# A change to a kernel

A Trainium2 kernel in Tile for eight cores. Each change is traced through the code before it is run; then its result is given, and at the end why.

## The inputs

From the reference program:

~~~python
kernel_name = 'mk_prb_d2_jaxref_r8_b97779'
~~~

The reference program's inputs, by name, type and shape, before any split over the cores:

~~~text
L0_attn_x: bfloat16 [2, 1024, 256]
L0_attn_Wq: bfloat16 [256, 256]
L0_attn_Wk: bfloat16 [256, 256]
L0_attn_Wv: bfloat16 [256, 256]
L0_attn_Wp: bfloat16 [256, 256]
L0_attn_bp: bfloat16 [256]
L0_ffn_W_fc: bfloat16 [1024, 256]
L0_ffn_W_proj: bfloat16 [256, 1024]
L1_attn_wq_a: bfloat16 [192, 256]
L1_attn_q_a_ln_w: bfloat16 [192]
L1_attn_wq_b: bfloat16 [3072, 192]
L1_attn_wkv_a: bfloat16 [128, 256]
L1_attn_kv_a_ln_w: bfloat16 [64]
L1_attn_wkv_b: bfloat16 [4096, 64]
L1_attn_wo: bfloat16 [256, 2048]
L1_ffn_w1: bfloat16 [704, 256]
L1_ffn_w2: bfloat16 [704, 256]
L1_ffn_w3: bfloat16 [256, 704]
~~~

## The kernel

This version passes the check below. Parts that the changes do not touch are left out, as marked.

~~~python
import numpy as np
import ml_dtypes
import concourse.bass as bass
from concourse import mybir, masks
CORES = ("core_a", "core_b", "hbm")
G = [list(range(8))]
L0_SHIFT = 50.0
L1_SHIFT = 0.0
RSUM_LO, RSUM_HI = 1e-35, 1e31
MASKED = -3e38
NEVER = -1e30
QK_SCALE = 192.0 ** -0.5
F32_EPS = 1.1920929e-07
def input_shard_spec():
    return {
        "L0_attn_x": (None, CORES, None),
        "L0_attn_Wp": (None, None),
        "L0_ffn_W_fc": (CORES, None),
        "L0_ffn_W_proj": (None, CORES),
        "L1_attn_wq_a": (CORES, None),
        "L1_attn_wkv_a": (CORES, None),
        "L1_attn_wq_b": (CORES, None),
# ... lines 23 to 28 left out
def rope_tables():
    inv = 1.0 / 10000.0 ** (np.arange(0, 64, 2, dtype=np.float32) / 64)
    f = np.arange(1024, dtype=np.float32)[:, None] * inv[None, :]
    emb = np.concatenate([f, f], axis=-1)
    return np.cos(emb), np.sin(emb)
def core_table():
# ... lines 35 to 37 left out
    for r in range(8):
        pos = 128 * (ji // 16) + 16 * r + ji % 16
        tab[r, :, 0:128] = np.tile(cos[pos].T, (2, 1))
        tab[r, :, 128:256] = np.tile(sin[pos].T, (2, 1))
        tab[r, :, 256:320] = cos[pos]
        s = sin[pos].copy()
        s[:, :32] *= -1.0
        tab[r, :, 320:384] = s
# ... lines 46 to 52 left out
def perm_table():
    m = np.zeros((64, 128), np.float32)
    for d in range(32):
        m[2 * d, d] = 1.0
        m[2 * d + 1, 32 + d] = 1.0
        m[2 * d + 1, 64 + d] = -1.0
        m[2 * d, 96 + d] = 1.0
    return m.astype(ml_dtypes.bfloat16)
def kernel(tc, ins, outs):
    nc = tc.nc
    dt = mybir.dt.bfloat16
    f32 = mybir.dt.float32
    A = mybir.ActivationFunctionType
    ALU = mybir.AluOpType
    AX = mybir.AxisListType
    out = outs[0]
    V, S, P, T = nc.vector, nc.scalar, nc.gpsimd, nc.tensor
# ... lines 70 to 73 left out
    with tc.sbuf_pool(name="sb", bufs=1) as sb, tc.sbuf_pool(name="wk", bufs=2) as wk, \
# ... lines 75 to 78 left out
        def tile(shape, name, dtype=dt):
            if name not in made:
                made[name] = sb.tile(shape, dtype, name=name)
            return made[name]
        def gps(shape, dtype=f32):
            return psG.tile(shape, dtype, name="g")
        def bcast(dst, src, pattern, kind="repeat", **kw):
            with tc.collective(replica_groups=G, shared_outs=[dst], sems=1) as cc:
                inc = cc.remote_dma_broadcast_einops(dst, src, remote_sem=cc.sems[0], **{kind: pattern}, **kw)
                cc.wait_inc(cc.sems[0], inc, acquire=[dst])
        def load(eng, shape, name, src):
            t = tile(shape, name)
            eng.dma_start(out=t[:], in_=src)
            return t
        wqkv = tile([128, 3, 2, 256], "wqkv")
        def load_w(eng, i, n):
            eng.dma_start(out=wqkv[:, i], in_=ins["L0_attn_" + n].rearrange("(c p) e -> p c e", p=128))
        wqb = ins["L1_attn_wq_b"].rearrange("(h d) r -> d h r", d=192)
        x_own = load(nc.sync, [128, 2, 256], "x_own", ins["L0_attn_x"].rearrange("b p e -> p b e"))
        ident = load(S, [128, 128], "ident", tab_d[0, :, 530:658])
        load_w(S, 0, "Wk")
        load_w(nc.sync, 1, "Wq")
        load_w(nc.sync, 2, "Wv")
        wfp = tile([128, 512], "wfp")
        nc.sync.dma_start(out=wfp[:, 0:256], in_=ins["L0_ffn_W_fc"][:, :])
        nc.sync.dma_start(out=wfp[:, 256:512].rearrange("p (c e) -> p c e", c=2), in_=ins["L0_ffn_W_proj"].rearrange("(c p) e -> p c e", p=128))
        wo = load(nc.sync, [128, 2, 256], "wo", ins["L1_attn_wo"].rearrange("(c p) e -> p c e", p=128))
        wkvb = load(nc.sync, [128, 2, 2, 64], "wkvb", ins["L1_attn_wkv_b"].rearrange("(h k d) c -> d h k c", h=2, d=128))
# ... lines 107 to 129 left out
        heater = [psA.tile([128, 512], f32, name="acc")]
        quiet = []
        def heat(n, spare=None):
            for _ in range(0 if quiet else n):
                T.matmul(heater[0][:] if spare is None else spare[:, 0], hot[:, 0:128], hot[:], start=True, stop=True)
        heat(5)
        shift0 = tile([128, 1], "shift0", f32)
        V.memset(shift0[:], -L0_SHIFT)
        sh1 = tile([128, 1], "sh1", f32)
        V.memset(sh1[:], -L1_SHIFT)
        warm = tile([128, 1], "warm", f32)
        S.preload_act_table_set("natural_log_exp_and_others")
        vtk = tile([128, 2, 16, 32], "vtk")
        Vt = tile([128, 8, 4, 32], "Vt")
        packD = tile([128, 1024], "packD")
        packC = tile([128, 192], "packC")
        def rsqrt(out_, in_):
            P.tensor_tensor(out_, in_, negh[0:in_.shape[0], 0:in_.shape[1]], ALU.pow)
        def ln_stats(x, nm):
            st = tile([128, 2, 6], nm + "st", f32)
            mv = tile([128, 2, 2], nm + "mv", f32)
            rs = tile([128, 2], nm + "rs", f32)
            for b in range(2):
                V.bn_stats(st[:, b], x[:, b])
            for b in range(2):
                V.bn_aggr(mv[:, b], st[:, b])
            V.tensor_scalar(rs[:], mv[:, :, 1], 1e-5, None, ALU.add)
            rsqrt(rs[:], rs[:])
            return mv, rs
        def ln_apply(x, y, mv, rs):
            for b in range(2):
                V.tensor_scalar(y[:, b], x[:, b], mv[:, b, 0:1], rs[:, b:b + 1], ALU.subtract, ALU.mult)
        def layernorm(x, y, nm):
            ln_apply(x, y, *ln_stats(x, nm))
        def transpose2(y, yT):
            ps = gps([128, 2, 256], dt)
            for kc in range(2):
                for b in range(2):
                    T.transpose(ps[:, kc, 128 * b:128 * b + 128], y[:, b, 128 * kc:128 * kc + 128], ident[:])
            V.tensor_copy(yT[:], ps[:])
        xm = tile([128, 2, 256], "xm")
        bcast(xm[:].rearrange("p b e -> p (b e)"), x_own[:].rearrange("p b e -> p (b e)"), "R (S i) f -> S (R i) f", "rearrange")
        wq = tile([128, 512], "wq")
        packA = tile([128, 512], "packA")
        allA = tile([128, 8, 512], "allA")
        gsum = tile([128, 4], "gsum", f32)
        gall = tile([128, 8, 4], "gall", f32)
        packB = tile([128, 80], "packB")
        allB = tile([128, 8, 2, 40], "allB")
        allD = tile([128, 8, 1024], "allD")
        allC1 = tile([128, 4, 8, 88], "allC1")
        allC2 = tile([128, 8, 6, 32], "allC2")
        wpT = tile([128, 2, 256], "wpT")
        woT = tile([128, 2, 256], "woT")
        xnm = tile([128, 2, 256], "xnm")
        xnmT = tile([128, 2, 256], "xnmT")
        h2 = tile([128, 8, 256], "h2")
        x1 = tile([128, 2, 256], "x1", f32)
        x1b = tile([128, 2, 256], "x1b", f32)
        def ternary(w, n, q, nm):
            sc = tile([128, n], nm + "sc", f32)
            scb = tile([128, n], nm + "scb")
            th = tile([128, 2, n], nm + "th")
            g = tile([128, 3, 64 * n], nm + "g")
            wv = w.rearrange("p (n k) -> p n k", k=64)
            b3 = [128, n, 64]
            gv = g[:].rearrange("p t (n k) -> p t n k", k=64)
            V.tensor_reduce(sc[:], wv, axis=AX.X, op=ALU.add, apply_absolute_value=True)
            V.tensor_scalar(scb[:], sc[:], 1.0 / 64, None, ALU.mult)
            V.tensor_scalar(scb[:], scb[:], 1e-8, None, ALU.max)
            V.tensor_scalar(th[:, 0], scb[:], 0.5, None, ALU.mult)
            V.tensor_scalar(th[:, 1], scb[:], -0.5, None, ALU.mult)
            V.tensor_tensor(gv[:, 0], wv, th[:, 0].unsqueeze(2).to_broadcast(b3), ALU.is_gt)
            V.tensor_tensor(gv[:, 1], wv, th[:, 1].unsqueeze(2).to_broadcast(b3), ALU.is_lt)
            V.tensor_tensor(gv[:, 2], gv[:, 0], gv[:, 1], ALU.subtract)
            V.tensor_tensor(q.rearrange("p (n k) -> p n k", k=64), gv[:, 2], scb[:].unsqueeze(2).to_broadcast(b3), ALU.mult)
        def transposed(dst, blocks, eng):
            ps = gps([128, 2, 256], dt)
            for kc in range(2):
                for o in range(2):
                    T.transpose(ps[:, kc, 128 * o:128 * o + 128], blocks(kc, o), ident[:])
            if eng is S:
                S.activation(dst, ps[:], A.Copy)
            else:
                V.tensor_copy(dst, ps[:])
        xT0 = tile([128, 2, 256], "xT0")
        transposed(xT0[:], lambda kc, o: x_own[:, o, 128 * kc:128 * kc + 128], V)
        mv0, rs0 = ln_stats(x_own, "ln0")
        heat(1)
        wT = tile([128, 2, 3, 256], "wT")
        def weightT(i):
            transposed(wT[:, :, i], lambda kc, o: wqkv[:, i, o, 128 * kc:128 * kc + 128], S)
        P.memset(vtk[:], 1.0)
        P.memset(packD[:, 256:1024], 0.0)
        P.memset(packC[:], 0.0)
        kvo = tile([128, 8, 2, 65], "kvo")
        P.memset(kvo[:, :, :, 64:65], 1.0)
        okc = tile([128, 2], "okc", f32)
        onecol = tile([128, 1], "onecol", f32)
        V.memset(onecol[:], 1.0)
        def count_safe(col, sums, tmp):
            V.tensor_scalar(tmp, sums, RSUM_LO, None, ALU.is_ge)
            V.scalar_tensor_tensor(tmp, sums, RSUM_HI, tmp, ALU.is_le, ALU.mult, accum_out=okc[:, col:col + 1])
        weightT(0)
        weightT(1)
        pkq = psS.tile([128, 2, 512], f32, name="S")
        pcs = psS.tile([128, 2, 512], f32, name="S")
        cs = tile([128, 3, 256], "cs")
        for kc in range(2):
            T.matmul(pcs[:, 0], ones[:], wT[:, kc, 0:2], start=(kc == 0), stop=(kc == 1))
        S.activation(cs[:, 0:2], pcs[:, 0].rearrange("p (k o) -> p k o", k=2), A.Copy)
        for b in range(2):
            for kc in range(2):
                T.matmul(pkq[:, b], xT0[:, kc, 128 * b:128 * b + 128], wT[:, kc, 0:2], start=(kc == 0), stop=(kc == 1))
        weightT(2)
        nmr = tile([128, 2], "nmr", f32)
        V.scalar_tensor_tensor(nmr[:], mv0[:, :, 0], -1.0, rs0[:], ALU.mult, ALU.mult)
        tb = tile([128, 2, 3, 256], "tb")
        kf = tile([128, 2, 16, 16], "kf", f32)
        ktk = tile([128, 2, 16, 32], "ktk")
        qtk = tile([128, 2, 16, 32], "qtk")
        def j16(ap):
            return ap.rearrange("p (j d) -> p j d", d=16)
        def centred(dst, src, b, i):
            V.scalar_tensor_tensor(dst, j16(src), rs0[:, b:b + 1], j16(tb[:, b, i]), ALU.mult, ALU.add)
        for b in range(2):
            V.tensor_scalar(tb[:, b, 0:2], cs[:, 0:2], nmr[:, b:b + 1], None, ALU.mult)
            centred(kf[:, b], pkq[:, b, 0:256], b, 0)
            S.activation(ktk[:, b, :, 0:16], kf[:, b], A.Copy)
            P.tensor_tensor(ktk[:, b, :, 16:32], kf[:, b], ktk[:, b, :, 0:16], ALU.subtract)
            centred(qtk[:, b, :, 0:16], pkq[:, b, 256:512], b, 1)
            S.activation(qtk[:, b, :, 16:32], qtk[:, b, :, 0:16], A.Copy)
        pv = psA.tile([128, 2, 256], f32, name="acc")
        pcv = gps([128, 256])
        for kc in range(2):
            T.matmul(pcv[:], ones[:], wT[:, kc, 2], start=(kc == 0), stop=(kc == 1))
        S.activation(cs[:, 2], pcv[:], A.Copy)
        for b in range(2):
            for kc in range(2):
                T.matmul(pv[:, b], xT0[:, kc, 128 * b:128 * b + 128], wT[:, kc, 2], start=(kc == 0), stop=(kc == 1))
        QT = tile([128, 1024], "QT")
        KT = tile([128, 1024], "KT")
        VT = tile([128, 1024], "VT")
        def heads(src, dst, j0, j1, copy, wide=False):
            ps = psS.tile([128, 2, 16, 64], dt, name="S")[:, 0] if wide else gps([128, 16, 64], dt)[:]
            for b in range(2):
                for j in range(j0, j1):
                    for hh in range(2):
                        h = 2 * b + hh
                        T.transpose(ps[32 * h:32 * h + 32, j - j0], src[64 * hh:64 * hh + 64, b, j, :],
                                    ident[64 * hh:64 * hh + 64, 64 * hh:64 * hh + 64])
            copy(dst[:].rearrange("p (t j) -> p j t", j=16)[:, j0:j1], ps[:, 0:j1 - j0])
        qwf = tile([96, 2], "qwf", f32)
        P.tensor_copy(qwf[:], qw[:])
        def prep_out():
            transposed(woT[:], lambda hd, oc: wo[:, oc, 128 * hd:128 * hd + 128], S)
            ps = gps([128, 2, 40], dt)
            for k in range(2):
                T.transpose(ps[:, k], wqkva[:, 128 * k:128 * k + 128], ident[0:40, 0:40])
            S.activation(packB[:], ps[:].rearrange("p k m -> p (k m)"), A.Copy)
        def prep_q(ck):
            ps = gps([96, 384])
            for hd in range(2):
                T.matmul(ps[:, 64 - 64 * hd:128 - 64 * hd], wqbn[:, hd, 96 * ck:96 * ck + 96], wkvb[:, hd, 0, :], start=True, stop=True)
            for hd in range(2):
                T.matmul(ps[:, 128:384].rearrange("p (k h c) -> p k h c", k=2, h=2)[:, :, hd, :],
                         wqbp[:, hd, 96 * ck:96 * ck + 96], perm[:].rearrange("p (k c) -> p k c", k=2), start=True, stop=True)
            S.activation(packD[0:96, 256 + 384 * ck:256 + 384 * ck + 384], ps[:], A.Copy, scale=qwf[:, ck:ck + 1])
        ln1 = ln_stats(xm, "ln1")
        prep_out()
        heads(qtk, QT, 0, 16, S.copy, True)
        heads(ktk, KT, 0, 8, V.tensor_copy, True)
        heads(ktk, KT, 8, 16, V.tensor_copy)
        prep_q(0)
        def bg_vtk(b):
            V.tensor_scalar(tb[:, b, 2], cs[:, 2], nmr[:, b:b + 1], None, ALU.mult)
            centred(vtk[:, b, :, 0:16], pv[:, b], b, 2)
        def bg_VT():
            heads(vtk, VT, 0, 8, S.copy)
            heads(vtk, VT, 8, 16, V.tensor_copy)
        def bg_Vt():
            for half in range(2):
                ps = gps([128, 4, 128], dt)
                for k in range(4):
                    T.transpose(ps[:, k], VT[:, 512 * half + 128 * k:512 * half + 128 * k + 128], ident[:])
                V.tensor_copy(Vt[:, 4 * half:4 * half + 4].rearrange("p k h d -> p k (h d)"), ps[:])
        def bg_packA():
            ps = gps([128, 4, 128], dt)
            for k in range(2):
                T.transpose(ps[:, k], wq[:, 128 * k:128 * k + 128], ident[:])
                T.transpose(ps[:, 2 + k], wq[:, 256 + 128 * k:384 + 128 * k], ident[:])
            V.tensor_copy(packA[:], ps[:].rearrange("p a b -> p (a b)"))
        def bg_wcomb():
            ps = gps([128, 256])
            for hd in range(2):
                T.matmul(ps[64 * hd:64 * hd + 64, :], wkvb[:, hd, 1, :], woT[:, hd, :], start=True, stop=True)
            S.activation(packD[:, 0:256], ps[:], A.Copy)
        gather = tc.collective(replica_groups=G, shared_outs=[allB[:], allA[:], allD[:], gall[:]], sems=4)
        cc = gather.__enter__()
        def share(k, dst, src):
            inc = cc.remote_dma_broadcast_einops(dst, src, remote_sem=cc.sems[k], repeat="R p f -> S p R f")
            cc.wait_inc(cc.sems[k], inc, acquire=[dst])
        w12q = tile([88, 2, 256], "w12q")
        w12g = tile([88, 2, 256], "w12g")
        w3q = tile([32, 704], "w3q")
        w3g = tile([32, 704], "w3g")
# ... lines 336 to 338 left out
        ones32 = tile([128, 128], "ones32", f32)
        fr = tile([128, 2], "fr", f32)
        hold = {}
        def bg_gsum():
            V.memset(gsum[:], 0.0)
            V.memset(ones32[:], 1.0)
            V.tensor_reduce(gsum[0:88, 0:2], w12[:], axis=AX.X, op=ALU.add, apply_absolute_value=True)
            V.tensor_reduce(gsum[0:32, 2:3], w3[:], axis=AX.X, op=ALU.add, apply_absolute_value=True)
        def bg_share():
            share(2, allA[:], packA[:])
            share(0, allB[:].rearrange("p r k m -> p r (k m)"), packB[:])
            share(1, allD[:], packD[:])
        def bg_share2():
            share(3, gall[:], gsum[:])
            gather.__exit__(None, None, None)
        def bg_wpT():
            transposed(wpT[:], lambda kc, oc: wp[:, oc, 128 * kc:128 * kc + 128], V)
        def bg_gs1():
            V.tensor_reduce(gs1[:], gall[:].rearrange("p r k -> p k r"), axis=AX.X, op=ALU.add)
        def bg_gth():
            ps = gps([128, 4])
            T.matmul(ps[:], ones32[:], gs1[:], start=True, stop=True)
            V.tensor_scalar(gth[:, 0], ps[:, 0:3], 1.0 / (704 * 256), 1e-8, ALU.mult, ALU.add)
            V.tensor_scalar(gth[:, 1], gth[:, 0], -0.5, None, ALU.mult)
            V.tensor_scalar(gth[:, 0], gth[:, 0], 0.5, None, ALU.mult)
        def bg_w12():
            for i in range(2):
                V.tensor_scalar(w12g[:, i], w12[:, i], gth[0:88, 1, i:i + 1], None, ALU.is_lt)
                V.scalar_tensor_tensor(w12q[:, i], w12[:, i], gth[0:88, 0, i:i + 1], w12g[:, i], ALU.is_gt, ALU.subtract)
        def bg_w3():
            V.tensor_scalar(w3g[:], w3[:], gth[0:32, 1, 2:3], 0.5, ALU.is_lt, ALU.mult)
            V.tensor_scalar(w3q[:], w3[:], gth[0:32, 0, 2:3], 0.5, ALU.is_gt, ALU.mult)
            V.tensor_tensor(w3q[:], w3q[:], w3g[:], ALU.subtract)
        def bg_packW():
            ps = gps([128, 352], dt)
            for i in range(2):
                for kc in range(2):
                    T.transpose(ps[:, 176 * i + 88 * kc:176 * i + 88 * kc + 88], w12q[:, i, 128 * kc:128 * kc + 128], ident[0:88, 0:88])
            V.tensor_copy(packW[:].rearrange("p k m -> p (k m)"), ps[:])
        def bg_packC():
            ps = gps([128, 192], dt)
            for k in range(6):
                n = 128 if k < 5 else 64
                T.transpose(ps[0:n, 32 * k:32 * k + 32], w3q[:, 128 * k:128 * k + n], ident[0:32, 0:32])
            V.tensor_copy(packC[:, 0:160], ps[:, 0:160])
            V.tensor_copy(packC[0:64, 160:192], ps[0:64, 160:192])
        def bg_shareC():
            with tc.collective(replica_groups=G, shared_outs=[allC1[:], allC2[:]], sems=1) as cc:
                inc = 0
                for k in range(4):
                    inc += cc.remote_dma_broadcast_einops(allC1[:, k], packW[:, k], remote_sem=cc.sems[0], repeat="R p f -> S p R f")
                inc += cc.remote_dma_broadcast_einops(allC2[:].rearrange("p r k m -> p r (k m)"), packC[:], remote_sem=cc.sems[0], repeat="R p f -> S p R f")
                cc.wait_inc(cc.sems[0], inc, acquire=[allC1[:], allC2[:]])
        def bg_hid(r2):
            ps = gps([128, 2, 256])
            for u in range(2):
                r = 2 * r2 + u
                for kc in range(2):
                    T.matmul(ps[:, u], allA[:, r, 128 * kc:128 * kc + 128], xnmT[:, kc, :], start=(kc == 0), stop=(kc == 1))
            sl = slice(2 * r2, 2 * r2 + 2)
            hr = wk.tile([128, 2, 256], dt, name="hr")
            V.tensor_scalar(hr[:], ps[:], 0.0, None, ALU.max)
            V.tensor_tensor(h2[:, sl], hr[:], hr[:], ALU.mult)
        def bg_gram():
            ps = gps([128, 2, 128])
            for b in range(2):
                for r in range(8):
                    hb = h2[:, r, 128 * b:128 * b + 128]
                    T.matmul(ps[:, b], hb, hb, start=(r == 0), stop=(r == 7))
            gj = tile([128, 128], "gj", f32)
            for b in range(2):
                V.scalar_tensor_tensor(gj[:], ps[:, b], 1.0 / 1024, ident[:], ALU.mult, ALU.mult, accum_out=fr[:, b:b + 1])
            V.tensor_scalar(fr[:], fr[:], F32_EPS, None, ALU.add)
            rsqrt(fr[:], fr[:])
        def bg_proj(b):
            ps = gps([128, 256])
            hold.setdefault("proj", []).append(ps)
            for r in range(8):
                T.matmul(ps[:], h2[:, r, 128 * b:128 * b + 128], allA[:, r, 256:512], start=(r == 0), stop=(r == 7))
        xb = tile([128, 2, 256], "xb", f32)
        def bg_bias():
            P.tensor_tensor(xb[:], xm[:], bp[:].unsqueeze(1).to_broadcast([128, 2, 256]), ALU.add)
        def bg_x1(b):
            V.scalar_tensor_tensor(x1b[:, b], hold["proj"][b][:], fr[:, b:b + 1], xb[:, b], ALU.mult, ALU.add)
        ctxS = tile([128, 8, 128], "ctxS")
        steps = [(c, kb) for c in range(2) for kb in range(4 * c + 4)]
        accs = {}
        ptiles = {}
        def scores0(s, hp):
            c, kb = steps[s]
            o = max(0, 128 * kb - 512 * c)
            n = 512 - o
            diag = kb >= 4 * c
            if hp == 0:
                ptiles[s] = pt.tile([128, 4, 512], dt, name="p")
            p = ptiles[s]
            st = psS.tile([128, 2, 512], f32, name="S")
            for u in range(2):
                h = 2 * hp + u
                T.matmul(st[:, u, 0:n], KT[32 * h:32 * h + 32, 128 * kb:128 * kb + 128],
                         QT[32 * h:32 * h + 32, 512 * c + o:512 * c + 512], start=True, stop=not diag)
            if diag:
                for u in range(2):
                    T.matmul(st[:, u, 0:128], ident[:], tri[:], start=False, stop=True)
            S.activation(p[:, 2 * hp:2 * hp + 2, 0:n], st[:, :, 0:n], A.Exp, bias=shift0[:], scale=0.25)
        def values0(s):
            c, kb = steps[s]
            o = max(0, 128 * kb - 512 * c)
            n = 512 - o
            if kb == 0:
                accs[c] = psA.tile([128, 512], f32, name="acc")
# ... lines 450 to 454 left out
            if kb == 4 * c + 3:
                (S.copy if c else V.tensor_copy)(ctxS[:, :, 64 * c:64 * c + 64].rearrange("p s (j i) -> p j s i", i=16),
                                                 acc[:].rearrange("p (j s i) -> p j s i", j=4, s=8))
        V_ = values0
        def S_(s, *between):
            scores0(s, 0)
            for f in between:
                f()
            scores0(s, 1)
        S_(0)
        heat(2)
        ln_apply(xm, xnm, *ln1)
        transpose2(xnm, xnmT)
        ternary(wfp[:], 8, wq[:], "t")
        heat(3)
        S_(1)
        prep_q(1)
        bg_wcomb()
        heat(3)
        S_(2)
        heat(2)
        bg_vtk(0)
        bg_packA()
        bg_share()
        bg_bias()
        bg_vtk(1)
        S_(3)
        heat(1)
        bg_VT()
        S_(4, lambda: heat(1))
        heat(1)
        bg_Vt()
        bg_gsum()
        bg_share2()
        S_(5, lambda: V_(0))
        V_(1)
        bg_hid(0)
        S_(6, lambda: V_(2))
        V_(3)
        bg_hid(1)
        S_(7, lambda: heat(2))
        V_(4)
        S_(8, lambda: V_(5), lambda: bg_hid(2))
        V_(6)
        bg_hid(3)
        S_(9, lambda: V_(7))
        bg_wpT()
        S_(10, lambda: V_(8))
        bg_gram()
        S_(11, lambda: V_(9))
        V_(10)
        V_(11)
        bg_proj(0)
        bg_x1(0)
        bg_proj(1)
        bg_x1(1)
        bg_gs1()
        def exact_rows(lhsT, rhs, pos, scale, values):
            st = psS.tile([128, 2, 512], f32, name="S")
            for u in range(2):
                T.matmul(st[:, u], lhsT, rhs[u], start=True, stop=True)
            xs = pt.tile([128, 2, 512], f32, name="p")
            xpq = pt.tile([128, 2, 8, 128], dt, name="p")
            xp, xpT = xpq[:, 0], xpq[:, 1]
            mx = tile([128, 1], "mx", f32)
            V.tensor_scalar(xs[:], tile([128, 2, 512], "iota", f32)[:], pos, MASKED, ALU.is_gt, ALU.mult)
            V.tensor_tensor(xs[:], st[:], xs[:], ALU.add)
            V.tensor_reduce(mx[:], xs[:].rearrange("p u k -> p (u k)"), axis=AX.X, op=ALU.max)
            V.tensor_scalar(mx[:], mx[:], -scale, None, ALU.mult)
            S.activation(xp.rearrange("p j k -> p (j k)"), xs[:].rearrange("p u k -> p (u k)"), A.Exp, bias=mx[:], scale=scale)
            ps = gps([128, 8, 128], dt)
            for j in range(8):
                T.transpose(ps[:, j], xp[:, j], ident[:])
            V.tensor_copy(xpT, ps[:])
            ps = gps([128, values[0].shape[-1]])
            for j in range(8):
                T.matmul(ps[:], xpT[:, j], values[j], start=(j == 0), stop=(j == 7))
            return ps
        def exact0():
# ... lines 534 to 537 left out
            for qb in range(8):
                for h in range(4):
# ... lines 540 to 543 left out
                    V.tensor_scalar(xo[:, h], ps[:], xr[:], None, ALU.mult)
                ps = gps([128, 128], dt)
                T.transpose(ps[:], xo[:].rearrange("p h d -> p (h d)"), ident[:])
                V.tensor_copy(ctxS[:, :, 16 * qb:16 * qb + 16], ps[:].rearrange("p (s i) -> p s i", i=16))
        def load_f32(src):
            t = tile([128, 8], "rows", f32)
            nc.sync.dma_start(out=t[:], in_=src[:, :])
            return t
        p1 = []
        def after_attention(exact):
            ctxR = tile([128, 8, 128], "ctxR")
            bcast(ctxR[:], ctxS[:], "R p S f -> S p R f", "rearrange")
            if not exact:
                for k in range(4):
                    pp = pt.tile([128, 2, 8, 128], dt, name="p")
                    for u in range(2):
                        j = 2 * k + u
                        if j:
                            P.memset(pp[:, u, :, 0:16 * j], 0.0)
                        p1.append(pp[:, u])
            ctx = tile([128, 2, 8, 2, 16], "ctx")
            rc = tile([128, 8, 4], "rc", f32)
            ps = gps([128, 8, 4, 32], dt)
            for k in range(8):
                T.transpose(ps[:, k].rearrange("p h d -> p (h d)"), ctxR[:, k], ident[:])
            V.reciprocal(rc[:], ps[:, :, :, 16])
            for b in range(2):
                V.tensor_tensor(ctx[:, b], ps[:, :, 2 * b:2 * b + 2, 0:16],
                                rc[:, :, 2 * b:2 * b + 2].unsqueeze(3).to_broadcast([128, 8, 2, 16]), ALU.mult)
            heat(3)
            ctxT = tile([128, 2, 2, 128], "ctxT")
            for b in range(2):
                ps = gps([128, 2, 128], dt)
                for kc in range(2):
                    T.transpose(ps[:, kc], ctx[:, b, 4 * kc:4 * kc + 4].rearrange("p r h d -> p (r h d)"), ident[:])
                (V.tensor_copy if b == 0 else S.copy)(ctxT[:, b], ps[:])
            xc = tile([128, 2, 256], "xc")
            st1 = tile([128, 2, 6], "st1", f32)
# ... lines 582 to 587 left out
            for b in range(2):
                ps = gps([128, 256])
                for kc in range(2):
                    T.matmul(ps[:], ctxT[:, b, kc], wpT[:, kc, :], start=(kc == 0), stop=(kc == 1))
                V.scalar_tensor_tensor(x1[:, b], ps[:], 1.0, x1b[:, b], ALU.mult, ALU.add, accum_out=sx[:, b:b + 1])
                V.tensor_scalar(xc[:, b], x1[:, b], 256.0, sx[:, b:b + 1], ALU.mult, ALU.subtract)
                heat(3)
                ps = gps([128, 2, 128], dt)
                for kc in range(2):
                    T.transpose(ps[:, kc], xc[:, b, 128 * kc:128 * kc + 128], ident[:])
                (S.copy if b == 0 else V.tensor_copy)(xcT[:, :, 128 * b:128 * b + 128], ps[:])
            for b in range(2):
                V.bn_stats(st1[:, b], x1[:, b])
            for b in range(2):
                V.bn_aggr(mv1[:, b], st1[:, b])
            V.tensor_scalar(v1, mv1[:, :, 1], 1e-5, 65536.0, ALU.add, ALU.mult)
            ev1 = tile([128, 2], "ev1", f32)
            V.tensor_scalar(ev1[:], v1, 1e-6, None, ALU.mult)
            heat(2)
            lkv = gps([128, 2, 128])
            lq = psA.tile([128, 2, 192], f32, name="acc")
            for dst, lo, hi in ((lkv, 0, 16), (lq, 16, 40)):
                for b in range(2):
                    for kc in range(2):
                        T.matmul(dst[:, b], xcT[:, kc, 128 * b:128 * b + 128], allB[:, :, kc, lo:hi], start=(kc == 0), stop=(kc == 1))
            heat(8)
            ktok = tile([128, 2, 128], "ktok")
            qn = tile([128, 2, 192], "qn")
# ... lines 616 to 618 left out
            for b in range(2):
                S.activation(junk[:, 0:64], lkv[:, b, 0:64], A.Square, scale=0.125, accum_out=ss[:, b:b + 1])
            for b in range(2):
                S.activation(junk[:], lq[:, b], A.Square, scale=192.0 ** -0.5, accum_out=ss[:, 2 + b:3 + b])
            kp = lkv[:, :, 64:128].rearrange("p b (n t) -> p b t n", t=2)
            ka = tile([128, 2, 64], "ka")
            kb_ = tile([128, 2, 64], "kb_")
            kpe = tile([128, 2, 64], "kpe")
            def rope(k, w):
                return tab[:, 256 + 32 * k:256 + 32 * k + 32 * w].rearrange("p (t n) -> p t n", t=w).unsqueeze(1).to_broadcast([128, 2, w, 32])
            V.tensor_tensor(ka[:].rearrange("p b (t n) -> p b t n", t=2), kp, rope(0, 2), ALU.mult)
            for t in range(2):
                V.tensor_tensor(kb_[:, :, 32 * t:32 * t + 32].unsqueeze(2), kp[:, :, 1 - t:2 - t], rope(2 + t, 1), ALU.mult)
            V.tensor_tensor(kpe[:], ka[:], kb_[:], ALU.add)
            S.activation(v16[:, 0], v1, A.Ln)
            for b in range(2):
                S.activation(v16[:, 1:3, b], ss[:].rearrange("p (k b) -> p k b", k=2)[:, :, b], A.Ln, bias=ev1[:, b:b + 1])
            S.activation(r16[:], v16[:], A.Exp, scale=-0.5)
            for b in range(2):
                V.tensor_scalar(ktok[:, b, 0:64], kpe[:, b], rs1[:, b:b + 1], None, ALU.mult)
            for b in range(2):
                V.scalar_tensor_tensor(ktok[:, b, 64:128], lkv[:, b, 0:64], rr[:, b:b + 1], kvw[:], ALU.mult, ALU.mult)
            kTl = tile([128, 2, 128], "kTl")
            ps = gps([128, 2, 128], dt)
            for b in range(2):
                T.transpose(ps[:, b], ktok[:, b], ident[:])
            V.tensor_copy(kTl[:], ps[:])
            kvl = tile([128, 2, 64], "kvl")
            for b in range(2):
                S.activation(qn[:, b], lq[:, b], A.Copy, scale=rr[:, 2 + b:3 + b])
            S.preload_act_table_set("exp_and_others")
            qlT = tile([96, 2, 256], "qlT")
            ps = gps([96, 2, 256], dt)
            for b in range(2):
                for ck in range(2):
                    T.transpose(ps[:, ck, 128 * b:128 * b + 128], qn[:, b, 96 * ck:96 * ck + 96], ident[:])
            V.tensor_copy(qlT[:], ps[:])
            V.tensor_copy(kvl[:], ktok[:, :, 64:128])
            if not exact:
                count_safe(0, rc[:], tile([128, 8, 4], "oks", f32)[:])
            heat(2)
            kTg = tile([128, 8, 2, 128], "kTg")
            kvg = tile([128, 8, 2, 64], "kvg")
# ... lines 662 to 670 left out
            def key_blocks(b):
                src = kTg[:, :, b, :].rearrange("p r (j i) -> p j r i", i=16)
                if b == 0:
                    S.copy(kTB[0:64, b].rearrange("p j (r i) -> p j r i", i=16), src[64:128])
                V.tensor_copy(kTA[:, b].rearrange("p j (r i) -> p j r i", i=16), src)
                V.tensor_copy(kTB[64:128, b], kTA[0:64, b])
                if b == 1:
                    V.tensor_copy(kTB[0:64, b], kTA[64:128, b])
                P.tensor_copy(kvo[:, :, b, 0:64], kvg[:, :, b, :])
# ... lines 680 to 682 left out
            def queries(b, c, early=False):
                if early:
                    st = psS.tile([128, 2, 512], f32, name="S")
# ... lines 686 to 698 left out
                c12 = wk.tile([128, 2, 2, 128], dt, name="c12")
# ... lines 700 to 706 left out
            def ffn_chunk(k):
                n = 128 if k < 5 else 64
                ps = gps([128, 2, 256])
                for i in range(2):
                    for kc in range(2):
                        T.matmul(ps[0:n, i], allC1[:, 2 * i + kc].rearrange("p r m -> p (r m)")[:, 128 * k:128 * k + n], xlT[:, kc, :],
                                 start=(kc == 0), stop=(kc == 1))
                th = wk.tile([128, 256], f32, name="th")
                S.activation(th[0:n], ps[0:n, 0], A.Tanh, scale=0.5)
                V.scalar_tensor_tensor(hid[0:n, k], th[0:n], 1.0, ps[0:n, 1], ALU.add, ALU.mult)
            def ffn_out(b):
                ps = gps([128, 256])
                for k in range(6):
                    n = 128 if k < 5 else 64
                    T.matmul(ps[:], hid[0:n, k, 128 * b:128 * b + 128], allC2[0:n, :, k, :], start=(k == 0), stop=(k == 5))
                add_out(b, ps)
# ... lines 723 to 748 left out
            def attn_out(b, q4):
                ps = gps([128, 256])
                for R in range(4 * q4, 4 * q4 + 4):
                    T.matmul(ps[:], xT[:, R, b, :], allD[:, R, 0:256], start=(R == 4 * q4), stop=(R == 4 * q4 + 3))
                add_out(b, ps)
            def run(g):
                for _ in g:
                    pass
# ... lines 757 to 765 left out
            def bg_xl():
                for b in range(2):
                    V.tensor_scalar(xl[:, b], xc[:, b], rs1[:, b:b + 1], None, ALU.mult)
# ... lines 769 to 778 left out
            def normalise(b, q4, aa):
                last = b == 1 and q4 == 1
                rc1 = rcs[:, 2 * b + q4]
                xn = wk.tile([128, 4, 2, 64], dt, name="xn")
# ... lines 783 to 785 left out
                if last:
# ... lines 787 to 789 left out
                    heat(4, psS.tile([128, 2, 512], f32, name="S"))
                yield
                if last:
# ... lines 793 to 795 left out
                    pn = psS.tile([128, 2, 512], f32, name="S")
# ... lines 797 to 811 left out
            def scores1(s):
                b, q4, j = steps1[s]
                n = 128 - 16 * j
                st = psS.tile([128, 2, 512], f32, name="S")
                sv = st[:, :, 0:4 * n].rearrange("p u (h q) -> p u h q", q=n)
                for u, kk in enumerate((kTA, kTB)):
                    T.matmul(sv[:, u], kk[:, b, j, :], qT[:, u, b, 4 * q4:4 * q4 + 4, 16 * j:128], start=True, stop=True)
                p = p1[j]
                S.activation(p[:, :, 16 * j:128].rearrange("p (u h) q -> p u h q", u=2), sv, A.Exp, bias=sh1[:], scale=QK_SCALE)
            def mask1(s):
                j = steps1[s][2]
                diag = p1[j][:, :, 16 * j:16 * j + 16]
                V.tensor_tensor(diag, diag, m16, ALU.mult)
            def values1(s):
                b, q4, j = steps1[s]
                if j == 0:
                    acc1[b, q4] = (psA.tile([128, 4, 65], f32, name="acc"), psA.tile([128, 4, 65], f32, name="acc"))
                aa = acc1[b, q4]
                p = p1[j]
                for h in range(8):
                    T.matmul(aa[h // 4][:, h % 4], p[:, h], kvo[:, j, b, :], start=(j == 0 and h % 4 == 0), stop=(j == 4 and h % 4 == 3))
                if j == 4:
                    g = normalise(b, q4, aa)
                    next(g)
                    pend.append(g)
# ... lines 837 to 881 left out
~~~

## The check

Each version is built for the chip and then run in the instruction-level simulator with its race detector on. The run must end, and the outputs must be finite and agree with the reference within bounds. A version can fail by a data race, a semaphore race, a deadlock, NaN or inf, wrong values, a read of memory that it has not written, or a refusal by the build. The simulator fills memory that was never written with NaN and refuses most reads of bytes that still belong to an earlier tile. Tile gives a tile its slot at its first write; tiles of one tag take their slots in the order in which the code first writes them, while other ready work may be reordered; a deadlock over slots is found when the kernel is built.

## Change 1, to the kernel above

~~~diff
--- before.py
+++ after.py
@@ -158,15 +158,17 @@
             return mv, rs
         def ln_apply(x, y, mv, rs):
             for b in range(2):
-                V.tensor_scalar(y[:, b], x[:, b], mv[:, b, 0:1], rs[:, b:b + 1], ALU.subtract, ALU.mult)
-        def layernorm(x, y, nm):
-            ln_apply(x, y, *ln_stats(x, nm))
+                P.tensor_scalar(y[:, b], x[:, b], mv[:, b, 0:1], rs[:, b:b + 1], ALU.subtract, ALU.mult)
         def transpose2(y, yT):
             ps = gps([128, 2, 256], dt)
             for kc in range(2):
                 for b in range(2):
                     T.transpose(ps[:, kc, 128 * b:128 * b + 128], y[:, b, 128 * kc:128 * kc + 128], ident[:])
             V.tensor_copy(yT[:], ps[:])
+        P.memset(vtk[:], 1.0)
+        P.memset(packC[:], 0.0)
+        kvo = tile([128, 8, 2, 65], "kvo")
+        P.memset(kvo[:, :, :, 64:65], 1.0)
         xm = tile([128, 2, 256], "xm")
         bcast(xm[:].rearrange("p b e -> p (b e)"), x_own[:].rearrange("p b e -> p (b e)"), "R (S i) f -> S (R i) f", "rearrange")
         wq = tile([128, 512], "wq")
@@ -186,23 +188,25 @@
         h2 = tile([128, 8, 256], "h2")
         x1 = tile([128, 2, 256], "x1", f32)
         x1b = tile([128, 2, 256], "x1b", f32)
-        def ternary(w, n, q, nm):
-            sc = tile([128, n], nm + "sc", f32)
-            scb = tile([128, n], nm + "scb")
-            th = tile([128, 2, n], nm + "th")
-            g = tile([128, 3, 64 * n], nm + "g")
-            wv = w.rearrange("p (n k) -> p n k", k=64)
-            b3 = [128, n, 64]
-            gv = g[:].rearrange("p t (n k) -> p t n k", k=64)
-            V.tensor_reduce(sc[:], wv, axis=AX.X, op=ALU.add, apply_absolute_value=True)
-            V.tensor_scalar(scb[:], sc[:], 1.0 / 64, None, ALU.mult)
-            V.tensor_scalar(scb[:], scb[:], 1e-8, None, ALU.max)
-            V.tensor_scalar(th[:, 0], scb[:], 0.5, None, ALU.mult)
-            V.tensor_scalar(th[:, 1], scb[:], -0.5, None, ALU.mult)
-            V.tensor_tensor(gv[:, 0], wv, th[:, 0].unsqueeze(2).to_broadcast(b3), ALU.is_gt)
-            V.tensor_tensor(gv[:, 1], wv, th[:, 1].unsqueeze(2).to_broadcast(b3), ALU.is_lt)
-            V.tensor_tensor(gv[:, 2], gv[:, 0], gv[:, 1], ALU.subtract)
-            V.tensor_tensor(q.rearrange("p (n k) -> p n k", k=64), gv[:, 2], scb[:].unsqueeze(2).to_broadcast(b3), ALU.mult)
+        tsc = tile([128, 8], "tsc", f32)
+        tscb = tile([128, 8], "tscb")
+        tth = tile([128, 2, 8], "tth")
+        tg = tile([128, 3, 512], "tg")
+        tgv = tg[:].rearrange("p t (n k) -> p t n k", k=64)
+        twv = wfp[:].rearrange("p (n k) -> p n k", k=64)
+        tb3 = [128, 8, 64]
+        def ternary_scale():
+            V.tensor_reduce(tsc[:], twv, axis=AX.X, op=ALU.add, apply_absolute_value=True)
+            V.tensor_scalar(tscb[:], tsc[:], 1.0 / 64, None, ALU.mult)
+            V.tensor_scalar(tscb[:], tscb[:], 1e-8, None, ALU.max)
+            V.tensor_scalar(tth[:, 1], tscb[:], -0.5, None, ALU.mult)
+            V.tensor_scalar(tth[:, 0], tscb[:], 0.5, None, ALU.mult)
+            P.tensor_tensor(tgv[:, 1], twv, tth[:, 1].unsqueeze(2).to_broadcast(tb3), ALU.is_lt)
+        def ternary_above():
+            V.tensor_tensor(tgv[:, 0], twv, tth[:, 0].unsqueeze(2).to_broadcast(tb3), ALU.is_gt)
+        def ternary_join():
+            V.tensor_tensor(tgv[:, 2], tgv[:, 0], tgv[:, 1], ALU.subtract)
+            V.tensor_tensor(wq[:].rearrange("p (n k) -> p n k", k=64), tgv[:, 2], tscb[:].unsqueeze(2).to_broadcast(tb3), ALU.mult)
         def transposed(dst, blocks, eng):
             ps = gps([128, 2, 256], dt)
             for kc in range(2):
@@ -219,11 +223,6 @@
         wT = tile([128, 2, 3, 256], "wT")
         def weightT(i):
             transposed(wT[:, :, i], lambda kc, o: wqkv[:, i, o, 128 * kc:128 * kc + 128], S)
-        P.memset(vtk[:], 1.0)
-        P.memset(packD[:, 256:1024], 0.0)
-        P.memset(packC[:], 0.0)
-        kvo = tile([128, 8, 2, 65], "kvo")
-        P.memset(kvo[:, :, :, 64:65], 1.0)
         okc = tile([128, 2], "okc", f32)
         onecol = tile([128, 1], "onecol", f32)
         V.memset(onecol[:], 1.0)
@@ -243,7 +242,10 @@
                 T.matmul(pkq[:, b], xT0[:, kc, 128 * b:128 * b + 128], wT[:, kc, 0:2], start=(kc == 0), stop=(kc == 1))
         weightT(2)
         nmr = tile([128, 2], "nmr", f32)
+        ternary_scale()
+        P.memset(packD[:, 256:1024], 0.0)
         V.scalar_tensor_tensor(nmr[:], mv0[:, :, 0], -1.0, rs0[:], ALU.mult, ALU.mult)
+        ternary_above()
         tb = tile([128, 2, 3, 256], "tb")
         kf = tile([128, 2, 16, 16], "kf", f32)
         ktk = tile([128, 2, 16, 32], "ktk")
@@ -294,36 +296,37 @@
             for hd in range(2):
                 T.matmul(ps[:, 128:384].rearrange("p (k h c) -> p k h c", k=2, h=2)[:, :, hd, :],
                          wqbp[:, hd, 96 * ck:96 * ck + 96], perm[:].rearrange("p (k c) -> p k c", k=2), start=True, stop=True)
-            S.activation(packD[0:96, 256 + 384 * ck:256 + 384 * ck + 384], ps[:], A.Copy, scale=qwf[:, ck:ck + 1])
+            V.tensor_scalar(packD[0:96, 256 + 384 * ck:256 + 384 * ck + 384], ps[:], qwf[:, ck:ck + 1], None, ALU.mult)
+        def bg_packA():
+            ps = gps([128, 4, 128], dt)
+            for k in range(2):
+                T.transpose(ps[:, k], wq[:, 128 * k:128 * k + 128], ident[:])
+                T.transpose(ps[:, 2 + k], wq[:, 256 + 128 * k:384 + 128 * k], ident[:])
+            S.copy(packA[:], ps[:].rearrange("p a b -> p (a b)"))
         ln1 = ln_stats(xm, "ln1")
+        ternary_join()
+        ln_apply(xm, xnm, *ln1)
         prep_out()
         heads(qtk, QT, 0, 16, S.copy, True)
         heads(ktk, KT, 0, 8, V.tensor_copy, True)
         heads(ktk, KT, 8, 16, V.tensor_copy)
-        prep_q(0)
+        bg_packA()
         def bg_vtk(b):
             V.tensor_scalar(tb[:, b, 2], cs[:, 2], nmr[:, b:b + 1], None, ALU.mult)
             centred(vtk[:, b, :, 0:16], pv[:, b], b, 2)
-        def bg_VT():
-            heads(vtk, VT, 0, 8, S.copy)
-            heads(vtk, VT, 8, 16, V.tensor_copy)
+        def bg_VT(k):
+            heads(vtk, VT, 8 * k, 8 * k + 8, V.tensor_copy)
         def bg_Vt():
             for half in range(2):
                 ps = gps([128, 4, 128], dt)
                 for k in range(4):
                     T.transpose(ps[:, k], VT[:, 512 * half + 128 * k:512 * half + 128 * k + 128], ident[:])
                 V.tensor_copy(Vt[:, 4 * half:4 * half + 4].rearrange("p k h d -> p k (h d)"), ps[:])
-        def bg_packA():
-            ps = gps([128, 4, 128], dt)
-            for k in range(2):
-                T.transpose(ps[:, k], wq[:, 128 * k:128 * k + 128], ident[:])
-                T.transpose(ps[:, 2 + k], wq[:, 256 + 128 * k:384 + 128 * k], ident[:])
-            V.tensor_copy(packA[:], ps[:].rearrange("p a b -> p (a b)"))
         def bg_wcomb():
             ps = gps([128, 256])
             for hd in range(2):
                 T.matmul(ps[64 * hd:64 * hd + 64, :], wkvb[:, hd, 1, :], woT[:, hd, :], start=True, stop=True)
-            S.activation(packD[:, 0:256], ps[:], A.Copy)
+            V.tensor_copy(packD[:, 0:256], ps[:])
         gather = tc.collective(replica_groups=G, shared_outs=[allB[:], allA[:], allD[:], gall[:]], sems=4)
         cc = gather.__enter__()
         def share(k, dst, src):
@@ -347,9 +350,9 @@
         def bg_share():
             share(2, allA[:], packA[:])
             share(0, allB[:].rearrange("p r k m -> p r (k m)"), packB[:])
-            share(1, allD[:], packD[:])
         def bg_share2():
             share(3, gall[:], gsum[:])
+            share(1, allD[:], packD[:])
             gather.__exit__(None, None, None)
         def bg_wpT():
             transposed(wpT[:], lambda kc, oc: wp[:, oc, 128 * kc:128 * kc + 128], V)
@@ -399,27 +402,26 @@
             hr = wk.tile([128, 2, 256], dt, name="hr")
             V.tensor_scalar(hr[:], ps[:], 0.0, None, ALU.max)
             V.tensor_tensor(h2[:, sl], hr[:], hr[:], ALU.mult)
-        def bg_gram():
-            ps = gps([128, 2, 128])
-            for b in range(2):
-                for r in range(8):
-                    hb = h2[:, r, 128 * b:128 * b + 128]
-                    T.matmul(ps[:, b], hb, hb, start=(r == 0), stop=(r == 7))
-            gj = tile([128, 128], "gj", f32)
-            for b in range(2):
-                V.scalar_tensor_tensor(gj[:], ps[:, b], 1.0 / 1024, ident[:], ALU.mult, ALU.mult, accum_out=fr[:, b:b + 1])
+        gj = tile([128, 128], "gj", f32)
+        def bg_gram(b):
+            ps = gps([128, 128])
+            for r in range(8):
+                hb = h2[:, r, 128 * b:128 * b + 128]
+                T.matmul(ps[:], hb, hb, start=(r == 0), stop=(r == 7))
+            V.scalar_tensor_tensor(gj[:], ps[:], 1.0 / 1024, ident[:], ALU.mult, ALU.mult, accum_out=fr[:, b:b + 1])
+        def bg_fr():
             V.tensor_scalar(fr[:], fr[:], F32_EPS, None, ALU.add)
             rsqrt(fr[:], fr[:])
-        def bg_proj(b):
-            ps = gps([128, 256])
-            hold.setdefault("proj", []).append(ps)
-            for r in range(8):
-                T.matmul(ps[:], h2[:, r, 128 * b:128 * b + 128], allA[:, r, 256:512], start=(r == 0), stop=(r == 7))
+        def bg_proj(b, k):
+            if k == 0:
+                hold[b] = gps([128, 256])
+            for r in range(4 * k, 4 * k + 4):
+                T.matmul(hold[b][:], h2[:, r, 128 * b:128 * b + 128], allA[:, r, 256:512], start=(r == 0), stop=(r == 7))
         xb = tile([128, 2, 256], "xb", f32)
         def bg_bias():
             P.tensor_tensor(xb[:], xm[:], bp[:].unsqueeze(1).to_broadcast([128, 2, 256]), ALU.add)
         def bg_x1(b):
-            V.scalar_tensor_tensor(x1b[:, b], hold["proj"][b][:], fr[:, b:b + 1], xb[:, b], ALU.mult, ALU.add)
+            V.scalar_tensor_tensor(x1b[:, b], hold[b][:], fr[:, b:b + 1], xb[:, b], ALU.mult, ALU.add)
         ctxS = tile([128, 8, 128], "ctxS")
         steps = [(c, kb) for c in range(2) for kb in range(4 * c + 4)]
         accs = {}
@@ -461,52 +463,42 @@
             for f in between:
                 f()
             scores0(s, 1)
+        bg_share()
         S_(0)
-        heat(2)
-        ln_apply(xm, xnm, *ln1)
         transpose2(xnm, xnmT)
-        ternary(wfp[:], 8, wq[:], "t")
-        heat(3)
-        S_(1)
+        bg_vtk(0)
+        bg_vtk(1)
+        bg_bias()
+        heat(1)
+        bg_VT(0)
+        S_(1, lambda: bg_VT(1))
+        S_(2, bg_Vt)
+        prep_q(0)
+        S_(3)
+        S_(4, lambda: V_(0))
         prep_q(1)
-        bg_wcomb()
-        heat(3)
-        S_(2)
-        heat(2)
-        bg_vtk(0)
-        bg_packA()
-        bg_share()
-        bg_bias()
-        bg_vtk(1)
-        S_(3)
-        heat(1)
-        bg_VT()
-        S_(4, lambda: heat(1))
-        heat(1)
-        bg_Vt()
-        bg_gsum()
-        bg_share2()
-        S_(5, lambda: V_(0))
-        V_(1)
         bg_hid(0)
-        S_(6, lambda: V_(2))
+        S_(5, lambda: V_(1), bg_wcomb)
+        bg_hid(1)
+        S_(6, lambda: V_(2), bg_gsum, bg_share2)
         V_(3)
-        bg_hid(1)
-        S_(7, lambda: heat(2))
-        V_(4)
-        S_(8, lambda: V_(5), lambda: bg_hid(2))
+        bg_hid(2)
+        S_(7, lambda: V_(4))
+        bg_hid(3)
+        S_(8, lambda: V_(5), bg_wpT)
+        bg_gram(0)
         V_(6)
-        bg_hid(3)
-        S_(9, lambda: V_(7))
-        bg_wpT()
+        S_(9, lambda: bg_gram(1), bg_fr)
+        V_(7)
+        bg_proj(0, 0)
         S_(10, lambda: V_(8))
-        bg_gram()
+        bg_proj(0, 1)
+        bg_x1(0)
         S_(11, lambda: V_(9))
         V_(10)
         V_(11)
-        bg_proj(0)
-        bg_x1(0)
-        bg_proj(1)
+        bg_proj(1, 0)
+        bg_proj(1, 1)
         bg_x1(1)
         bg_gs1()
         def exact_rows(lhsT, rhs, pos, scale, values):
~~~

### Trace

1. The diff by hunks.
 - `ln_apply` moves to `P.tensor_scalar`; `layernorm` is deleted.
 - Memsets of `vtk`, `packC` and `kvo` move ahead of the `xm` broadcast.
 - `ternary` splits into `ternary_scale`, `ternary_above` and `ternary_join`. Its tiles are `tsc`, `tscb`, `tth`, `tg`, and the is_lt compare goes to GpSimd.
 - `packD[:, 256:1024]` memset moves after `ternary_scale`.
 - `prep_q` and `bg_wcomb` evacuate on Vector; `bg_packA` on Scalar, and is called earlier.
 - `bg_VT` takes a half.
 - `share(1, allD)` moves from `bg_share` to `bg_share2`.
 - `bg_gram` is per batch, `bg_fr` is new, and `bg_proj` runs in two halves through `hold[b]`.
 - The step list is reordered.

2. GpSimd `ln_apply`. Operands: `x` is `xm` in SBUF, `y` is `xnm` in SBUF, scalars `mv[:, b, 0:1]` and `rs[:, b:b + 1]` are [128,1] fp32 in SBUF. No PSUM is touched, so the rule that GpSimd cannot reach PSUM is kept. Both scalars share a dtype. The Trainium skill does not list a compare or pointer-scalar limit for GpSimd. The writer of `mv` and `rs` is `ln_stats(xm, "ln1")`, called two lines above `ln_apply(xm, xnm, *ln1)`. The `rs` value is last written by GpSimd's own `rsqrt` on the same partitions, so each core reads its own rows, and Tile orders it besides.

3. GpSimd compare. `P.tensor_tensor(tgv[:, 1], twv, tth[:, 1]...broadcast, ALU.is_lt)` reads `wfp` and `tth` and writes `tg`, all SBUF bf16. `tth[:, 1]` is written on Vector just before it. `ternary_above` writes `tgv[:, 0]`, elements 0 to 511; the compare writes 512 to 1023, so they are disjoint. `ternary_join` reads both, a tracked RAW across engines. Values: above minus below, times `tscb`, is the old formula. With n=8 the shapes are [128,8,64]; tile names `tsc`, `tscb`, `tth`, `tg` equal what `nm="t"` gave. `wq` is made before these definitions, and `wfp` is loaded at the top.

4. Moved memsets. Do the names exist? `vtk` and `packC` are made beside `Vt` and `packD`, before `rsqrt`; `kvo` is made in the moved block. `vtk` gets 1.0 everywhere, then `centred(vtk[:, b, :, 0:16], ...)` replaces 16 of 32 columns; column 16 stays 1.0 for the row sum. The `packD` memset precedes both `prep_q` calls in program order, so rows 96 to 127 stay zero and rows 0 to 95 are then overwritten.

5. Is `packD` complete at `share(1, ...)`? Columns 256:640 come from `prep_q(0)` after `S_(2)`, 640:1024 from `prep_q(1)` after `S_(4)`, 0:256 from `bg_wcomb` inside `S_(5)`. The share is inside `S_(6)`. All written first. `gsum` is written by `bg_gsum`, the item before `bg_share2`. `packB` comes from `prep_out`, and `packA` from `bg_packA`, which follows `ternary_join`; both precede `bg_share`.

6. Semaphores of `gather`: indices 2, 0, 3, 1 are each used once, each with its own `inc` and `cc.wait_inc(..., acquire=[dst])`. No semaphore meets two increments. Could cores wait on each other for ever? Every core makes each send before its own wait on that send's semaphore, and the data sent is local, in the same order on all cores.

7. A new pattern: `bg_hid(0)` and `bg_hid(1)` read `allA` before `gather.__exit__`; formerly they came after it. `share(2, ...)` has by then waited its full increment and acquired `allA`, and nothing later writes `allA`. `allD` and `gall` are still awaited, but their bytes are other tiles. The data has landed. How the builder treats an acquired output before exit is not printed beyond that argument.

8. Evacuations. `prep_q`: Vector reads one PSUM input [96,384] with an SBUF fp32 scalar and writes SBUF bf16, legal. Its 1536 bytes fit one bank. `bg_wcomb` copies [128,256] to SBUF. `S.copy` of the bf16 transposes in `bg_packA` is a legal PSUM read.

9. Does the PSUM "g" tag deadlock with a held tile? `bg_proj(0, 0)` takes `hold[0]`, then `S_(10, lambda: V_(8))` uses the S and acc tags in its printed lines (values0 is partly left out), and then `bg_proj(0, 1)`, `bg_x1(0)`. No printed g tile is requested between them. r=0 has start, r=7 stop, and r=1 to 6 neither; the tile owns its bank, so no other first matmul clears its bits. `hold[1]` is opened and closed contiguously.

10. "acc" slots: `pv` is last read by `bg_vtk(1)`, before `V_(0)` first writes `accs[0]`. The heater keeps one slot as before.

11. "p" slots: formerly `S_(5)` wrote p tile 5 before `V_(0)`, so six were live. Now `S_(4)` writes tile 4 before `V_(0)`: tiles 0 to 4. In `S_(6)`, 2 to 6 are live, again five. At `S_(9)`, 7 to 9; at `S_(11)`, 9 to 11. The demand fell.

12. Attention data: `bg_VT(0)`, `bg_VT(1)` fill `VT`, `bg_Vt` in `S_(2)` reads it, and `V_(0)` in `S_(4)` reads `Vt`. Each of V 0 to 11 runs once, after its own scores.

13. Gram: `bg_gram(0)` follows `bg_hid(3)`, so all eight `h2` rows exist. `bg_gram(1)` then `bg_fr` run in `S_(9)`, writing both `fr` columns before the rsqrt; `bg_x1(0)` comes later. `gj` is rewritten by the same engine under Tile's tracking. `xb` is written by `bg_bias` near the start.

14. Deleted names: no printed line calls `ternary`, `layernorm` or `hold["proj"]`; the unseen lines cannot be checked.

15. Weighing: no fault follows from the printed lines. The riskiest access is the read of `allA` inside the open collective, closed by `cc.wait_inc(cc.sems[k], inc, acquire=[dst])`; next are the two new GpSimd operations, whose operands are all in SBUF. The forecast is a pass.

Verdict before the run: it passes the check (chance of passing: 80 in 100).

### Result

The version was refused by the build.

~~~text
AssertionError: tensor_tensor on nc.gpsimd: is_lt with in0 dt.bfloat16, in1 dt.bfloat16 and out dt.bfloat16 has no Pool-engine datapath: with a floating-point out the Pool engine runs only pow, or add, subtract and mult on floating-point inputs (neuron-cc: NCC_IBIR766 "the Pool engine only supports pow/add/subtract/mult for float TensorTensor", or NCC_IXCG966 / NCC_IXCG083 when in0 is a 32- or 64-bit integer); use nc.vector.tensor_tensor
~~~

## Trying a fix

The message refuses a `tensor_tensor` on `nc.gpsimd` with `is_lt`, where in0, in1 and out are all bfloat16. With a floating-point out, the Pool engine runs only pow, or add, subtract and mult on floating-point inputs. The line is the last of `ternary_scale`, `P.tensor_tensor(tgv[:, 1], twv, tth[:, 1]..., ALU.is_lt)`: `wfp`, `tth` and `tg` all take the default dtype `dt`. The change moved this compare from `V` to `P`; step 3 checked its memory and order, not its operation. A repair can give the compare an engine that runs it. Vector ran it before and runs the is_gt of `ternary_above`, so only the engine changes and the split stays. The other printed `P.tensor_tensor` calls use pow, subtract or add. `ln_apply` uses `P.tensor_scalar` with subtract and mult, no compare.

~~~diff
--- before.py
+++ after.py
@@ -202,5 +202,5 @@
             V.tensor_scalar(tth[:, 1], tscb[:], -0.5, None, ALU.mult)
             V.tensor_scalar(tth[:, 0], tscb[:], 0.5, None, ALU.mult)
-            P.tensor_tensor(tgv[:, 1], twv, tth[:, 1].unsqueeze(2).to_broadcast(tb3), ALU.is_lt)
+            V.tensor_tensor(tgv[:, 1], twv, tth[:, 1].unsqueeze(2).to_broadcast(tb3), ALU.is_lt)
         def ternary_above():
             V.tensor_tensor(tgv[:, 0], twv, tth[:, 0].unsqueeze(2).to_broadcast(tb3), ALU.is_gt)
~~~

The compare returns to the engine that ran it in the passing version, with the same operands and dtypes, so the refusal goes. No tile or byte is added, and `ternary_join` still follows both compares. The build stopped at this line, so later ones are untested: `ln_apply` on GpSimd with two pointer scalars, the read of `allA` in the open collective, and the new slot order. None shows a fault in printed lines; a pass is likely. Chance of passing: 82 in 100.

The patched version passed the check.

The pass confirms that moving the `is_lt` compare to `V` cures the fault for the check; the patched version was not run on a chip. It also clears the forecast's untested points in this order, though none was tested alone. Given up is the compare on GpSimd beside Vector's work; `ternary_scale` is otherwise as the change made it. The compare could equally stand in `ternary_above`, beside `is_gt`.

## Why change 1 failed

The build's own message decides the case: what GpSimd may do in a `tensor_tensor` depends on the ALU operation together with the dtypes, not only on where the operands lie. Before the change both compares of `ternary` ran on `V`, and the printed `P.tensor_tensor` calls had only add, subtract and pow. No order of events or slot count matters.

On a chip. The build refuses this version, so no program exists and nothing reaches a chip.

The trace in hindsight. Step 3 went wrong. It tested memory, overlap, dependency and values, yet never asked whether GpSimd has the compare for a floating-point output. Step 2 had touched on a compare limit for GpSimd, but for `ln_apply`, which has no compare, and step 3 did not take the question up. Step 15 again rested on the operands being in SBUF.

The printed code gave the warning. The old `ternary` kept both compares on `V`, and every printed `P.tensor_tensor` used pow, subtract or add. That pattern is not the rule itself, but it marked the operation as untested on that engine.

Step 6 speaks of each core's own wait, and step 7 says that `share(2, ...)` has by then waited its full increment; both take `cc.wait_inc` for a wait that runs. By default it only announces a count and executes nothing. The read of `allA` in `bg_hid` is what waits, because `allA` is in `acquire=`. The conclusion there survives. The other new GpSimd operation, `P.tensor_scalar` with subtract and mult, stands in the patched version, which passed.

To carry over. When a change moves a `tensor_tensor` from Vector to GpSimd, check the ALU operation together with the dtypes, not only the operands' memory: with a floating-point output, a compare such as `is_lt` is refused there.
